# A change to a kernel

A Trainium2 kernel in raw Bass. Each change is traced through the code before it is run; then its result is given, and at the end why.

## The inputs

From the reference program:

~~~python
kernel_name = 'mk_lm_tower_d2_tok_ids256_r4_f3cadc'
~~~

The reference program's inputs, by name, type and shape:

~~~text
x: int32 [32, 512]
L0_tok_emb_table: float32 [25001, 64]
L0_tok_geo_table: float32 [25001, 64]
L0_tok_visit_table: float32 [25001, 24]
L0_tok_w_item: float32 [64, 64]
L0_tok_b_item: float32 [64]
L0_tok_w_geo: float32 [64, 64]
L0_tok_b_geo: float32 [64]
L0_tok_w_visit: float32 [24, 64]
L0_tok_b_visit: float32 [64]
L0_tok_w_fuse: float32 [192, 64]
L0_tok_b_fuse: float32 [64]
L0_tok_ln_gamma: float32 [64]
L0_tok_ln_beta: float32 [64]
L0_attn_ln1_g: float32 [64]
L0_attn_ln1_b: float32 [64]
L0_attn_mln_g: float32 [64]
L0_attn_mln_b: float32 [64]
L0_attn_w_in: float32 [64, 256]
L0_attn_conv_w: float32 [4, 128]
L0_attn_conv_b: float32 [128]
L0_attn_w_xproj: float32 [128, 100]
L0_attn_w_dt: float32 [4, 128]
L0_attn_b_dt: float32 [128]
L0_attn_A_log: float32 [128, 48]
L0_attn_D: float32 [128]
L0_attn_w_out: float32 [128, 64]
L0_attn_ln2_g: float32 [64]
L0_attn_ln2_b: float32 [64]
L0_attn_fc1_w: float32 [64, 128]
L0_attn_bn1_s: float32 [128]
L0_attn_bn1_b: float32 [128]
L0_attn_Wr: float32 [128, 128]
L0_attn_Wi: float32 [128, 128]
L0_attn_rb: float32 [128]
L0_attn_ib: float32 [128]
L0_attn_fc2_w: float32 [128, 64]
L0_attn_bn2_s: float32 [64]
L0_attn_bn2_b: float32 [64]
L0_ffn_sW1: float32 [64, 64]
L0_ffn_sb1: float32 [64]
L0_ffn_sW2: float32 [64, 128]
L0_ffn_sb2: float32 [128]
L0_ffn_sW3: float32 [128, 64]
L0_ffn_sb3: float32 [64]
L0_ffn_eW1: float32 [4, 64, 128]
L0_ffn_eb1: float32 [4, 128]
L0_ffn_eW2: float32 [4, 128, 64]
L0_ffn_eb2: float32 [4, 64]
L0_ffn_eW3: float32 [4, 64, 64]
L0_ffn_eb3: float32 [4, 64]
L0_ffn_gW: float32 [64, 4]
L0_ffn_gb: float32 [4]
L1_attn_edge_index: int32 [2, 16384]
L1_attn_edge_attr: float32 [16384, 3]
L1_attn_Wq: float32 [64, 64]
L1_attn_bq: float32 [64]
L1_attn_Wk: float32 [64, 64]
L1_attn_bk: float32 [64]
L1_attn_Wv: float32 [64, 64]
L1_attn_bv: float32 [64]
L1_attn_Wo: float32 [64, 64]
L1_attn_bo: float32 [64]
L1_attn_We: float32 [3, 8]
L1_attn_be: float32 [8]
L1_ffn_router_w: float32 [8, 64]
L1_ffn_w1: float32 [8, 64, 64]
L1_ffn_b1: float32 [8, 64]
L1_ffn_w2: float32 [8, 64, 64]
L1_ffn_b2: float32 [8, 64]
~~~

## The kernel

This version passes the check below. Parts that the changes do not touch are left out, as marked.

~~~python
from contextlib import ExitStack
import concourse.bass as bass
from concourse import mybir
F32 = mybir.dt.float32
BF16 = mybir.dt.bfloat16
I32 = mybir.dt.int32
ALU = mybir.AluOpType
ACT = mybir.ActivationFunctionType
AX = mybir.AxisListType
P = 128
SEQS, L, D = 32, 512, 64
C = L // P
G = SEQS * C
# ... lines 14 to 16 left out
DIN, DST, DTR = 128, 48, 4
CONV = 4
FD = 128
HEADS, HD = 8, 8
EDGES = 16384
E0, E1 = 4, 8
ds = bass.ds
class Count:
    def __init__(self, base=0):
        self.base, self.n = base, 0
    def up(self):
        self.n += 1
        return 1
    @property
    def value(self):
        return self.base + self.n
def past(n):
    return n + 1
def arm(nc, sems):
    with nc.Block() as block:
        @block.sync
        def _(sp):
            for s in sems:
                sp.sem_inc(s, 1)
# ... lines 41 to 46 left out
def rows3(tile, g0, n):
    return tile[:, ds(g0, n), :]
def layer_norm(nc, name, src, dst, eps, gamma=None, beta=None):
    W = 16
    steps = G // W
    with ExitStack() as ctx:
# ... lines 53 to 60 left out
        spread = ctx.enter_context(nc.semaphore(f"{name}_spread"))
        rooted = ctx.enter_context(nc.semaphore(f"{name}_rooted"))
        scaled = ctx.enter_context(nc.semaphore(f"{name}_scaled"))
        block = ctx.enter_context(nc.Block())
# ... lines 65 to 109 left out
        block = ctx.enter_context(nc.Block())
# ... lines 111 to 125 left out
def embed(nc, w, H):
    with ExitStack() as ctx:
        def sb(name, shape, dt=F32):
            return ctx.enter_context(nc.sbuf_tensor(name, shape, dt))
# ... lines 130 to 147 left out
        with ExitStack() as zero:
            zeroed = zero.enter_context(nc.semaphore("tok_zeroed"))
# ... lines 150 to 161 left out
        with ExitStack() as run:
            sems = []
            def sem(name):
                sems.append(run.enter_context(nc.semaphore(name)))
                return sems[-1]
# ... lines 167 to 171 left out
            passed, ids_ready, at_ready = sem("tok_passed"), sem("ids_ready"), sem("at_ready")
            gathered = w["gathered"][0:2]
            turned = [sem(f"turned{p}") for p in range(2)]
            emb_kept = [sem(f"emb_kept{p}") for p in range(2)]
            pair_copied, visit_copied = sem("pair_copied"), sem("visit_copied")
            projected, gelus, fused, stored = sem("projected"), sem("gelus"), sem("fused"), sem("stored")
            arm(nc, sems)
            block = run.enter_context(nc.Block())
            @block.gpsimd
            def _(pool):
                pool.wait_ge(ids_ready, past(1))
                with pool.Fori(0, SEQS // 2) as i:
                    for p in range(2):
                        b = i * 2 + p
                        pool.wait_ge(turned[p], past(i))
                        pool.wait_ge(emb_kept[p], past(i))
                        nc.gpsimd.tensor_copy(at[p][:], rows_at[:, ds(b * C, C)]).then_inc(at_ready, 1)
# ... lines 189 to 196 left out
            def _(pe):
                with pe.Fori(0, SEQS // 2) as i:
                    for p in range(2):
# ... lines 200 to 204 left out
                        for c in range(C):
                            nc.tensor.transpose(ps_pair[:, c * P:(c + 1) * P], rows[p][:, c, 0:P], w["ident"][:])
                        for c in range(C):
                            last = nc.tensor.transpose(ps_visit[:, c * P:(c + 1) * P], rows[p][:, c, P:ROW],
                                                       w["ident"][:])
                        last.then_inc(turned[p], 1)
# ... lines 211 to 214 left out
                        nc.tensor.matmul(ps_vh[:], w_visit[:], visitT[:], start=True, stop=True).then_inc(projected, 1)
# ... lines 216 to 225 left out
            def _(vec):
                vec.tensor_scalar(rows_at[:], ids[:], 0.0, float(ITEMS), ALU.max, ALU.min).then_inc(ids_ready, 1)
                vec.tensor_scalar(keep[:], ids[:], 0.0, 0.1, ALU.not_equal, ALU.mult).then_inc(ids_ready, 1)
                with vec.Fori(0, SEQS // 2) as i:
                    for p in range(2):
                        b = i * 2 + p
                        vec.wait_ge(turned[p], past(i + 1))
                        nc.vector.tensor_copy(pairT[:], ps_pair[:]).then_inc(pair_copied, 1)
                        nc.vector.tensor_copy(rows3(emb, b * C, C), rows[p][:, :, 0:D]).then_inc(emb_kept[p], 1)
            @block.scalar
            def _(act):
                with act.Fori(0, SEQS // 2) as i:
                    for p in range(2):
                        b = i * 2 + p
                        act.wait_ge(turned[p], past(i + 1))
                        nc.scalar.activation(visitT[:], ps_visit[:], ACT.Copy).then_inc(visit_copied, 1)
                        act.wait_ge(projected, past(b + 1))
                        act.wait_ge(fused, past(b))
                        nc.scalar.activation(pair_h[:], ps_ph[:], ACT.Gelu, bias=b_pair[:])
                        nc.scalar.activation(visit_h[0:D, :], ps_vh[:], ACT.Gelu, bias=b_visit[:]).then_inc(gelus, 1)
                        act.wait_ge(fused, past(b + 1))
                        act.sem_inc(passed, 1)
                        nc.scalar.activation(rows3(H, b * C, C), ps_fuse[:], ACT.Gelu).then_inc(stored, 1)
        layer_norm(nc, "tok_ln", H, H, 1e-5, gamma, beta)
        with ExitStack() as run:
            masked = run.enter_context(nc.semaphore("tok_masked"))
            block = run.enter_context(nc.Block())
            @block.vector
            def _(vec):
                W = 16
                with vec.Fori(0, G // W) as k:
                    vec.tensor_tensor(rows3(H, k * W, W), rows3(H, k * W, W),
                                      keep[:, ds(k * W, W)].unsqueeze(2).to_broadcast([P, W, D]),
                                      ALU.mult).then_inc(masked, 1)
                    vec.wait_ge(masked, k * 2 + 1)
                    vec.tensor_tensor(rows3(H, k * W, W), rows3(H, k * W, W), rows3(emb, k * W, W),
                                      ALU.add).then_inc(masked, 1)
def move(nc, name, dst, src):
    with ExitStack() as ctx:
        moved = ctx.enter_context(nc.semaphore(f"{name}_moved"))
        block = ctx.enter_context(nc.Block())
        @block.sync
        def _(sp):
            sp.dma_start(dst, src).then_inc(moved, 16)
            sp.wait_ge(moved, 16)
def clear(nc, name, tile):
    with ExitStack() as ctx:
        cleared = ctx.enter_context(nc.semaphore(f"{name}_cleared"))
        block = ctx.enter_context(nc.Block())
        @block.vector
        def _(vec):
            vec.memset(tile, 0.0).then_inc(cleared, 1)
def mamba_inputs(nc, w, H, X, scr):
    with ExitStack() as ctx:
        def sb(name, shape, dt=F32):
            return ctx.enter_context(nc.sbuf_tensor(name, shape, dt))
        T = sb("pre_T", [P, G, D])
        norms = [sb(f"pre_{n}", [P, D]) for n in ("g1", "b1", "g2", "b2")]
        w_in = sb("pre_w_in", [D, 2 * DIN])
        w_bc = sb("pre_w_bc", [DIN, 2 * DST])
        w_dtin = sb("pre_w_dtin", [DIN, DTR])
        w_dt = sb("pre_w_dt", [DTR, DIN])
        taps = sb("pre_taps", [DIN, CONV])
        conv_b = sb("pre_conv_b", [DIN, 1])
        dt_b = sb("pre_dt_b", [DIN, 1])
        load(nc, "pre_w", [
            (norms[0][:], spread_row(w["L0_attn_ln1_g"])), (norms[1][:], spread_row(w["L0_attn_ln1_b"])),
            (norms[2][:], spread_row(w["L0_attn_mln_g"])), (norms[3][:], spread_row(w["L0_attn_mln_b"])),
            (w_in[:], w["L0_attn_w_in"]), (w_bc[:], w["L0_attn_w_xproj"][:, DTR:]),
            (w_dtin[:], w["L0_attn_w_xproj"][:, 0:DTR]), (w_dt[:], w["L0_attn_w_dt"]),
            (taps[:], w["conv_taps"]), (conv_b[:], column(w["L0_attn_conv_b"])),
            (dt_b[:], column(w["L0_attn_b_dt"]))])
# ... lines 298 to 434 stand in the diff
ROUNDS = DST // NR
PAIRS = SEQS // 2
AHEAD = 8
LOG_EPS = -27.631021115928547
def selective_scan(nc, w, X, scr):
    with ExitStack() as ctx:
        def sb(name, shape, dt=F32):
            return ctx.enter_context(nc.sbuf_tensor(name, shape, dt))
        sems = []
        def sem(name):
            sems.append(ctx.enter_context(nc.semaphore(name)))
            return sems[-1]
        A = sb("A", [DIN, DST])
        skip = sb("skip", [DIN, 1])
        w_out = sb("w_out", [DIN, D])
        sel_f = sb("sel_f", [3 * NR, NR, P])
        sel = sb("sel", [3 * NR, NR, P], BF16)
        ones = sb("scan_ones", [P, L])
        bias = sb("scan_bias", [P, 1])
        load(nc, "scan_w", [(A[:], w["L0_attn_A_log"]), (skip[:], column(w["L0_attn_D"])),
                            (w_out[:], w["L0_attn_w_out"]), (sel_f[:], w["scan_select"])])
        T2 = 2 * L
        delta = [sb(f"delta{p}", [DIN, 2, L]) for p in range(2)]
        u = [sb(f"u{p}", [DIN, 2, L]) for p in range(2)]
        gate = sb("gate", [DIN, 2, L])
        bc = [sb(f"bc{p}", [3 * NR, 2 * ROUNDS, 2, L], BF16) for p in range(2)]
        du = sb("du", [DIN, 2, L])
        after = sb("after", [DIN, 2, L])
        GA = 3
        decay = [sb(f"decay{k}", [DIN, 2, L]) for k in range(2 * GA)]
        guard = [sb(f"guard{k}", [DIN, 2, L]) for k in range(2 * GA)]
        h = [sb(f"h{k}", [DIN, 2, L]) for k in range(2)]
        hg = [sb(f"hg{k}", [DIN, 2, L]) for k in range(3)]
        ch = [sb(f"ch{k}", [DIN, 2, L]) for k in range(2)]
        y = sb("y", [DIN, 2, L])
        ps_b = [ctx.enter_context(nc.psum_tensor(f"ps_b{k}", [DIN, 2, L], F32)) for k in range(2)]
        ps_c = ctx.enter_context(nc.psum_tensor("ps_c", [DIN, 2, L], F32))
        ps_y = ctx.enter_context(nc.psum_tensor("ps_y", [DIN, 2, L], F32))
        ps_o = ps_c[:, 0, :].rearrange("p (g d) -> p g d", d=D)
        passed, a_step = sem("scan_passed"), sem("a_step")
        loaded = [sem(f"scan_loaded{p}") for p in range(2)]
        gate_in = sem("gate_in")
        y_step = [sem(f"y_step{p}") for p in range(2)]
        prepared, b_ready, c_ready = sem("prepared"), sem("b_ready"), sem("c_ready")
        decayed, guarded, fed = sem("decayed"), sem("guarded"), sem("fed")
        scanned, multiplied, weighted, summed = sem("scanned"), sem("multiplied"), sem("weighted"), sem("h_summed")
        y_done, projected, added = sem("y_done"), sem("out_projected"), sem("x_added")
        arm(nc, sems)
        block = ctx.enter_context(nc.Block())
        def done(n):
            return past(n + (AHEAD + 1))
        LOADS = 2 + 6
        @block.sync
        def _(sp):
            with sp.Fori(0, PAIRS // 2) as i:
                for p in range(2):
                    pair = i * 2 + p
                    sp.wait_ge(y_step[p], past(i))
                    sp.dma_start(delta[p][:], scr["delta"][:, ds(pair * 2, 2), :]).then_inc(loaded[p], 16)
                    sp.dma_start(u[p][:], scr["u"][:, ds(pair * 2, 2), :]).then_inc(loaded[p], 16)
                    for part in range(3):
                        for half in range(2):
                            src = scr["bc"][half * DST:(half + 1) * DST, part, ds(pair * 2, 2), :]
                            sp.dma_start(bc[p][part * NR:(part + 1) * NR, half * ROUNDS:(half + 1) * ROUNDS],
# ... lines 499 to 501 left out
                    sp.dma_start(gate[:], scr["gate"][:, ds(pair * 2, 2), :]).then_inc(gate_in, 16)
        @block.tensor
        def _(pe):
            def spread(dst, p, r, j, half):
                for s in range(2):
                    last = nc.tensor.matmul(dst[:, s, :], sel[:, r, :], bc[p][:, ds(half * ROUNDS + j, 1), s, :],
# ... lines 508 to 513 left out
            with pe.Fori(0, PAIRS // 2) as i:
                for p in range(2):
                    pair = i * 2 + p
                    pe.wait_ge(loaded[p], past(i * (16 * LOADS) + 16 * LOADS))
                    def b_item(r, j):
                        pe.wait_ge(scanned, done(pair * DST + j * NR + r - 2))
                        pe.sem_inc(passed, 1)
                        spread(ps_b[r % 2], p, r, j, 0).then_inc(b_ready, 1)
                    def c_item(r, j):
                        n = pair * DST + j * NR + r
                        pe.wait_ge(weighted, done(n - 1))
                        pe.sem_inc(passed, 1)
                        spread(ps_c, p, r, j, 1).then_inc(c_ready, 1)
                    def y_item(r, j, first=False, final=False):
                        n = pair * DST + j * NR + r
                        pe.wait_ge(weighted, done(n))
                        for s in range(2):
                            last = nc.tensor.matmul(ps_y[:, s, :], w["ident"][:], ch[r % 2][:, s, :],
                                                    start=first, stop=final)
# ... lines 533 to 565 left out
                    last.then_inc(projected, 1)
        @block.scalar
        def _(act):
# ... lines 569 to 572 left out
            with act.Fori(0, PAIRS // 2) as i:
                for p in range(2):
# ... lines 575 to 577 left out
                    def round_(j):
                        for k in range(NR // GA):
                            for r in range(k * GA, k * GA + GA):
                                n = pair * DST + j * NR + r
                                act.wait_ge(scanned, done(n - 2 * GA))
                                act.sem_inc(passed, 1)
                                nc.scalar.activation(decay[r % (2 * GA)][:, :, 1:], delta[p][:, :, 1:], ACT.Exp,
                                                     scale=A[:, ds(j * NR + r, 1)]).then_inc(decayed, 1)
                            for r in range(k * GA, k * GA + GA):
                                n = pair * DST + j * NR + r
                                act.wait_ge(multiplied, done(n - 2 * GA))
                                act.sem_inc(passed, 1)
                                nc.scalar.activation(guard[r % (2 * GA)][:], after[:], ACT.Sigmoid,
                                                     scale=A[:, ds(j * NR + r, 1)],
                                                     bias=bias[:]).then_inc(guarded, 1)
# ... lines 593 to 595 left out
        def _(pool):
            pool.sem_inc(multiplied, AHEAD)
            with pool.Fori(0, PAIRS) as pair:
                with pool.Fori(0, ROUNDS) as j:
                    for r in range(NR):
                        n = pair * DST + j * NR + r
                        pool.wait_ge(guarded, done(n))
                        pool.wait_ge(weighted, done(n - 3))
                        pool.wait_ge(scanned, done(n))
                        nc.gpsimd.tensor_tensor(hg[r % 3][:], h[r % 2][:], guard[r % (2 * GA)][:],
                                                ALU.mult).then_inc(multiplied, 1)
# ... lines 607 to 673 left out
        block = ctx.enter_context(nc.Block())
# ... lines 675 to 680 left out
class Stage:
    def __init__(self, nc, ctx, name):
        self.nc, self.ctx, self.name, self.sems = nc, ctx, name, []
    def one(self, name, shape, dt=F32):
        return self.ctx.enter_context(self.nc.sbuf_tensor(f"{self.name}_{name}", shape, dt))
    def two(self, name, shape, dt=F32):
        return [self.one(f"{name}{p}", shape, dt) for p in range(2)]
    def bank(self, name, shape, dt=F32):
        return self.ctx.enter_context(self.nc.psum_tensor(f"{self.name}_{name}", shape, dt))
    def banks(self, name, shape, dt=F32):
        return [self.bank(f"{name}{p}", shape, dt) for p in range(2)]
    def counter(self, name):
        self.sems.append(self.ctx.enter_context(self.nc.semaphore(f"{self.name}_{name}")))
        return self.sems[-1]
    def counters(self, name):
        return [self.counter(f"{name}{p}") for p in range(2)]
    def block(self):
        arm(self.nc, self.sems)
        return self.ctx.enter_context(self.nc.Block())
class Slots:
    def __init__(self, unroll, first, start, stop, last):
        self.unroll, self.first, self.start, self.last = unroll, first, start, last
        self.turns = (stop - start) // unroll
    def run(self, eng, slot):
        for k in range(self.first, self.start):
            slot(0, k)
        with eng.Fori(0, self.turns) as i:
            for k in range(self.start, self.start + self.unroll):
                slot(i, k)
        for k in range(self.start + self.turns * self.unroll, self.last):
            slot(0, k)
    def live(self, i, k):
        return not isinstance(i, int) or 0 <= k < SEQS
    def before(self, i, k):
        return max(0, min(k, SEQS)) if isinstance(i, int) else i * self.unroll + k
    def through(self, i, k):
        return self.before(i, k + 1)
    def round_of(self, i, k):
        return i + k // self.unroll
def wait(eng, sem, n):
    if not isinstance(n, int) or n > 0:
        eng.wait_ge(sem, past(n))
def fourier_mixer(nc, w, H):
    with ExitStack() as ctx:
        s = Stage(nc, ctx, "fft")
        T = s.one("T", [P, G, D])
# ... lines 727 to 758 left out
        cur = s.two("cur", [P, C, D])
        ps_a, ps_b = s.banks("ps_a", [P, L]), s.banks("ps_b", [P, L])
        ps_c, ps_d = s.banks("ps_c", [P, C, FD]), s.banks("ps_d", [P, L])
        passed, ready = s.counter("passed"), s.counter("ready")
        cur_ready, turned, rowsT_ready = s.counters("cur_ready"), s.counters("turned"), s.counters("rowsT_ready")
# ... lines 764 to 767 left out
        block = s.block()
# ... lines 769 to 783 left out
                        last = nc.tensor.transpose(ps_a[p][0:D, c * P:(c + 1) * P], cur[p][:, c, :], w["ident"][:])
# ... lines 785 to 862 left out
def router(nc, w, name, T, xT, route_w, experts):
    with ExitStack() as ctx:
        s = Stage(nc, ctx, f"{name}_route")
        logits = route_w["logits"]
        cur = s.two("cur", [P, C, D])
# ... lines 868 to 870 left out
        passed, ready = s.counter("passed"), s.counter("ready")
        cur_ready, turned = s.counters("cur_ready"), s.counters("turned")
        kept, copied = s.counters("kept"), s.counters("copied")
        scored, saved = s.counters("scored"), s.counters("saved")
        block = s.block()
# ... lines 876 to 890 left out
                        last = nc.tensor.transpose(ps_t[p][:, c * P:(c + 1) * P], cur[p][:, c, :], w["ident"][:])
# ... lines 892 to 923 left out
        def sb(n, shape):
            return ctx.enter_context(nc.sbuf_tensor(f"{name}_{n}", shape, F32))
# ... lines 926 to 934 left out
        block = ctx.enter_context(nc.Block())
# ... lines 936 to 993 left out
GATE_ROWS = 2 * PART_ROW + E1
def gate_parts(nc, name, comb, parts, experts, ones):
    with ExitStack() as ctx:
        rest = ctx.enter_context(nc.sbuf_tensor(f"{name}_rest", [P, G, experts], F32))
        step = ctx.enter_context(nc.semaphore(f"{name}_step"))
        block = ctx.enter_context(nc.Block())
# ... lines 1000 to 1014 left out
def expert_ffn(nc, w, H):
    with ExitStack() as outer:
        xT = outer.enter_context(nc.sbuf_tensor("ffn_xT", [P, SEQS * L], F32))
        gates = outer.enter_context(nc.sbuf_tensor("ffn_gates", [P, G, GATE_ROWS], BF16))
        with ExitStack() as ctx:
            T = ctx.enter_context(nc.sbuf_tensor("ffn_T", [P, G, D], F32))
# ... lines 1021 to 1028 left out
        with ExitStack() as ctx:
# ... lines 1030 to 1054 left out
            cur = s.two("cur", [P, C, GATE_ROWS])
# ... lines 1056 to 1072 left out
            cur_ready, turned, gT_ready = s.counter("cur_ready"), s.counter("turned"), s.counter("gT_ready")
            first, first_act = s.counter("first"), s.counter("first_act")
            second, second_act = s.counter("second"), s.counter("second_act")
            spread, gated = s.counter("spread"), s.counter("gated")
# ... lines 1077 to 1079 left out
            pipe = Slots(2, -1, 2, SEQS - 1, SEQS + 1)
            live, before, through = pipe.live, pipe.before, pipe.through
            @block.gpsimd
            def _(pool):
                def slot(i, k):
                    if live(i, k + 1):
                        wait(pool, first, before(i, k) * N1)
                        nc.gpsimd.tensor_copy(x[(k + 1) % 2][:], xT[:, ds(before(i, k + 1) * L, L)]).then_inc(x_ready, 1)
                        wait(pool, turned, before(i, k))
                        nc.gpsimd.tensor_copy(cur[(k + 1) % 2][:], gates[:, ds(before(i, k + 1) * C, C), :]).then_inc(cur_ready, 1)
                pipe.run(pool, slot)
            @block.tensor
            def _(pe):
                def layer_1(i, k, n):
# ... lines 1094 to 1098 left out
                    for n in items:
                        up = slice(D, P) if n % 2 else slice(0, D)
# ... lines 1101 to 1126 left out
                        last = nc.tensor.transpose(ps_t[:, c * P:(c + 1) * P], cur[k % 2][:, c, :], w["ident"][:])
# ... lines 1128 to 1146 left out
                def slot(i, k):
# ... lines 1148 to 1178 left out
            def _(act):
                def act_1(i, k, n):
                    wait(act, first, before(i, k) * N1 + n + 1)
                    if n == E0:
                        to, bias = s1[k % 2][:], sb1[:]
                    else:
                        to, bias = h1[n % 2][n // 2][:], eb1[:, n:n + 1]
                    m = D if n == E0 else P
                    nc.scalar.activation(to, ps_1[(k * N1 + n) % 2][0:m, :], ACT.Relu, bias=bias).then_inc(first_act, 1)
                def act_2(i, k, n):
# ... lines 1189 to 1191 left out
                    to, bias = (h2[n][k % 2], eb2[:, n:n + 1]) if n < 2 else (s2[k % 2], sb2[:])
                    nc.scalar.activation(to[:], ps_2[(k * N2 + n) % 2][:], ACT.Relu, bias=bias).then_inc(second_act, 1)
                def slot(i, k):
                    if live(i, k):
                        act_1(i, k, 0)
                        act_1(i, k, 1)
                    if live(i, k - 1):
                        wait(act, halved, through(i, k - 1))
                        wait(act, out_done, before(i, k - 1))
                        nc.scalar.activation(halves[:], ps_e[:], ACT.Copy).then_inc(halves_ready, 1)
                    if live(i, k):
                        for step, n in ((act_1, 2), (act_1, 3), (act_2, 0), (act_1, E0), (act_2, 1), (act_2, 2)):
                            step(i, k, n)
                    if live(i, k + 1):
                        wait(act, gT_ready, through(i, k + 1))
                        wait(act, spread, before(i, k) * 2)
                        nc.scalar.activation(gb[(k + 1) % 2][:], gT[(k + 1) % 2][:], ACT.Copy).then_inc(gb_ready, 1)
                pipe.run(act, slot)
            @block.vector
            def _(vec):
                def gate(i, k, q):
# ... lines 1213 to 1215 left out
                def slot(i, k):
                    if live(i, k):
                        gate(i, k, 0)
                    if live(i, k + 1):
                        wait(vec, turned, through(i, k + 1))
                        wait(vec, halved, before(i, k))
                        nc.vector.tensor_copy(gT[(k + 1) % 2][:], ps_t[:]).then_inc(gT_ready, 1)
                    if live(i, k):
                        gate(i, k, 1)
                    if live(i, k - 1):
                        wait(vec, out_done, through(i, k - 1))
                        g0 = before(i, k - 1) * C
                        vec.tensor_tensor(rows3(H, g0, C), rows3(H, g0, C), ps_o[:], ALU.add).then_inc(added, 1)
                nc.vector.tensor_copy(pick_b[:], pick[:]).then_inc(ready, 1)
                pipe.run(vec, slot)
def edge_bias(nc, w, bias_scr):
    W = 2048
    steps = EDGES // W
    with ExitStack() as ctx:
# ... lines 1235 to 1241 left out
        last, found = s.one("last", [P, C]), s.one("found", [P, C])
# ... lines 1243 to 1245 left out
        value, term = s.one("value", [P, HEADS, C]), s.one("term", [P, HEADS, C])
        parts, rest = s.one("parts", [HEADS * C, 3, P], BF16), s.one("rest", [HEADS * C, P])
# ... lines 1248 to 1253 left out
        passed, made, used = s.counter("passed"), s.counter("made"), s.counters("used")
        fix_step = s.counter("fix_step")
        turned, high, rest_ready, mid = s.counter("turned"), s.counter("high"), s.counter("rest_ready"), s.counter("mid")
        gathered = w["gathered"][2]
        stored = s.counter("stored")
        block = s.block()
# ... lines 1260 to 1273 left out
        def _(vec):
            with vec.Fori(0, steps // 2) as i:
                for p in range(2):
# ... lines 1277 to 1285 left out
                    for c in range(C):
# ... lines 1287 to 1291 left out
                        if c % 2:
                            for q in range(2):
                                vec.wait_ge(matched[q], past(n + 1))
                                done = vec.tensor_reduce(last_of[:, ds(k * C + c - 1 + q, 1)], match[q][:], AX.X, ALU.max)
# ... lines 1296 to 1332 left out
            nc.tensor.transpose(ps_v[:], value[:].rearrange("p h c -> p (h c)"), w["ident"][:]).then_inc(turned, 1)
# ... lines 1334 to 1339 left out
PARTS = 3
# ... lines 1341 to 1344 left out
UNROLL = 4
def edge_attention(nc, w, H):
# ... lines 1347 to 1352 left out
    with ExitStack() as ctx:
        T = ctx.enter_context(nc.sbuf_tensor("attn_T", [P, G, D], F32))
        layer_norm(nc, "ln_a", H, T, 1e-5)
        move(nc, "attn_rows", rows_scr, T[:])
    with ExitStack() as ctx:
# ... lines 1358 to 1386 left out
        cur = s.one("cur", [P, C, D])
        parts, rest = s.one("parts", [P, PARTS, L], BF16), s.one("rest", [P, L])
# ... lines 1389 to 1398 left out
        ps_m = s.bank("ps_m", [P, L])
        passed, ready = s.counter("passed"), s.counter("ready")
# ... lines 1401 to 1403 left out
        turned, x_copied = s.counter("turned"), s.counter("x_copied")
# ... lines 1405 to 1413 left out
        block = ctx.enter_context(nc.Block())
# ... lines 1415 to 1417 left out
        pipe = Slots(UNROLL, -1, 4, SEQS - 2, SEQS + 4)
        live, before, through, round_of = pipe.live, pipe.before, pipe.through, pipe.round_of
# ... lines 1420 to 1492 left out
                    last = nc.tensor.transpose(ps_m[:, c * P:(c + 1) * P], o_rows[quad][:, c * P:(c + 1) * P], w["ident"][:])
# ... lines 1494 to 1511 left out
                            last = nc.tensor.transpose(ps_m[0:D, c * P:(c + 1) * P], cur[:, c, :], w["ident"][:])
# ... lines 1513 to 1522 left out
                        nc.tensor.transpose(ps_m[0:ROWS, 0:P], peaks[(k - 1) % UNROLL][:], w["ident"][:]).then_inc(pk_done, 1)
# ... lines 1524 to 1562 left out
            def slot(i, k):
                for step in range(STEPS):
                    if step == 4 and live(i, k + 1):
                        wait(act, qk_done, through(i, k + 1))
                        wait(act, qk_stored, before(i, k + 1) * (16 * STACK_DMAS))
                        nc.scalar.activation(parts[:, 0, :], ps_m[:], ACT.Copy).then_inc(qk_high, 1)
                    if step == 6 and live(i, k - 1):
                        wait(act, pk_done, through(i, k - 1))
                        wait(act, peak_stored, before(i, k - 1) * 16)
                        nc.scalar.activation(peak_parts[:, 0, :], ps_m[0:ROWS, 0:P], ACT.Copy, scale=-1.0).then_inc(pk_high, 1)
                    if step == 7 and live(i, k - 3):
                        copy_out(i, k - 3, 1)
                    if step == 15 and live(i, k - 2):
                        copy_out(i, k - 2, 0)
                    if live(i, k - 2):
                        n, h, c = step, step // 2 % QUAD, step % 2 * 2
                        quad = n // (COLS // 2)
                        wait(act, col_scored, before(i, k - 2) * COLS + n + 1)
                        if n % (COLS // 2) == 0:
                            wait(act, o_done, before(i, k - 2) * 2 + quad - 1)
                        nc.scalar.activation(probs[quad][:, h, c:c + 2, :], ps_col[n % 2][:], ACT.Exp).then_inc(powered, 1)
                    if step == 5 and live(i, k + 1):
                        wait(act, qk_rest, through(i, k + 1))
                        nc.scalar.activation(parts[:, 1, :], rest[:], ACT.Copy).then_inc(qk_mid, 1)
                    if step == 7 and live(i, k - 1):
                        wait(act, pk_rest, through(i, k - 1))
                        nc.scalar.activation(peak_parts[:, 1, :], peak_rest[:], ACT.Copy).then_inc(pk_mid, 1)
# ... lines 1590 to 1709 left out
                def slot(i, k):
                    if live(i, k + 1):
                        wait(pool, first, before(i, k) * pairs)
                        nc.gpsimd.tensor_copy(x[(k + 1) % 2][:], xT[:, ds(before(i, k + 1) * L, L)]).then_inc(x_ready, 1)
                        wait(pool, turned, before(i, k))
                        nc.gpsimd.tensor_copy(cur[(k + 1) % 2][:], gates[:, ds(before(i, k + 1) * C, C), :]).then_inc(cur_ready, 1)
# ... lines 1716 to 1739 left out
                        last = nc.tensor.transpose(ps_t[:, c * P:(c + 1) * P], cur[k % 2][:, c, :], w["ident"][:])
# ... lines 1741 to 1757 left out
                def slot(i, k):
                    if live(i, k):
                        first_layers(i, k, 0)
                        spread_gates(i, k, 0)
                    if live(i, k + 1):
                        turn_gates(i, k + 1, (0, 1))
                    if live(i, k):
                        spread_gates(i, k, 1)
                    if live(i, k - 1):
                        output_halves(i, k - 1)
                    if live(i, k + 1):
                        turn_gates(i, k + 1, (2, 3))
                    if live(i, k):
                        first_layers(i, k, 2)
                    if live(i, k - 1):
                        output(i, k - 1, 0)
                    if live(i, k):
                        spread_gates(i, k, 2)
                    if live(i, k - 1):
                        output(i, k - 1, 1)
                        output(i, k - 1, 2)
                    if live(i, k):
                        spread_gates(i, k, 3)
                    if live(i, k - 1):
                        output(i, k - 1, 3)
# ... lines 1783 to 1786 left out
                def slot(i, k):
                    for q in range(pairs):
                        if live(i, k):
                            wait(act, first, before(i, k) * pairs + q + 1)
                            if q == 0:
                                wait(act, gated, before(i, k - 1) * pairs)
                            nc.scalar.activation(h[q][k % 2][:], ps_1[q % 2][:], ACT.Gelu, bias=b1[:, q:q + 1]).then_inc(gelus, 1)
                        if q == 1 and live(i, k - 1):
                            wait(act, halved, through(i, k - 1))
                            wait(act, out_done, before(i, k - 1))
                            nc.scalar.activation(halves[:], ps_e[:], ACT.Copy).then_inc(halves_ready, 1)
                    if live(i, k + 1):
                        wait(act, gT_ready, through(i, k + 1))
                        wait(act, spread, before(i, k) * pairs)
                        nc.scalar.activation(gb[(k + 1) % 2][:], gT[(k + 1) % 2][:], ACT.Copy).then_inc(gb_ready, 1)
# ... lines 1802 to 1804 left out
                def slot(i, k):
                    if live(i, k):
                        for q in range(pairs):
                            wait(vec, spread, before(i, k) * pairs + q + 1)
                            wait(vec, gelus, before(i, k) * pairs + q + 1)
                            if q == 0:
                                wait(vec, halved, before(i, k - 1))
                            vec.tensor_tensor(hg[q][k % 2][:], h[q][k % 2][:], ps_g[q % 2][:], ALU.mult).then_inc(gated, 1)
                    if live(i, k + 1):
                        wait(vec, turned, through(i, k + 1))
                        wait(vec, halved, before(i, k))
                        nc.vector.tensor_copy(gT[(k + 1) % 2][:], ps_t[:]).then_inc(gT_ready, 1)
                    if live(i, k - 1):
                        wait(vec, out_done, through(i, k - 1))
                        g0 = before(i, k - 1) * C
                        vec.tensor_tensor(rows3(H, g0, C), rows3(H, g0, C), ps_o[:], ALU.add).then_inc(added, 1)
# ... lines 1821 to 1825 left out
        ident = ctx.enter_context(nc.sbuf_tensor("ident", [P, P], F32))
# ... lines 1827 to 1833 left out
        scr = {n: nc.dram_tensor(f"scratch_{n}", shape, dt).ap() for n, shape, dt in (
            ("H", (P, G, D), F32), ("gate", (DIN, SEQS, L), F32), ("u", (DIN, SEQS, L), F32),
            ("delta", (DIN, SEQS, L), F32), ("bc", (2 * DST, 3, SEQS, L), BF16))}
# ... lines 1837 to 1907 left out
~~~

## The check

Each version is built for the chip and then run in the instruction-level simulator with its race detector on. The run must end, and the outputs must be finite and agree with the reference within bounds. A version can fail by a data race, a semaphore race, a deadlock, NaN or inf, wrong values, a read of memory that it has not written, or a refusal by the build. The simulator fills memory that was never written with NaN and refuses most reads of bytes that still belong to an earlier tile.

## Change 1, to the kernel above

~~~diff
--- before.py
+++ after.py
@@ -298,137 +298,158 @@
         layer_norm(nc, "ln_x", H, X, 1e-5)
         layer_norm(nc, "ln_1", X, T, 1e-3, norms[0], norms[1])
         layer_norm(nc, "ln_2", T, T, 1e-3, norms[2], norms[3])
-        sems = []
-        def sem(name):
-            sems.append(ctx.enter_context(nc.semaphore(name)))
-            return sems[-1]
-        cur = [sb(f"pre_cur{p}", [P, C, D]) for p in range(2)]
-        mT = sb("pre_mT", [D, L])
-        conv = sb("pre_conv", [DIN, L])
-        u = [sb(f"pre_u{p}", [DIN, L]) for p in range(2)]
-        gate = [sb(f"pre_gate{p}", [DIN, L]) for p in range(2)]
-        delta = [sb(f"pre_delta{p}", [DIN, L]) for p in range(2)]
-        parts = [sb(f"pre_parts{p}", [2 * DST, 3, L], BF16) for p in range(2)]
-        rest = sb("pre_rest", [2 * DST, L])
-        dts = sb("pre_dts", [DTR, L])
-        size = sb("pre_size", [DIN, L])
-        soft = sb("pre_soft", [DIN, L])
-        ps_m = ctx.enter_context(nc.psum_tensor("ps_m", [D, L], F32))
-        ps_xm = ctx.enter_context(nc.psum_tensor("ps_xm", [DIN, L], F32))
-        ps_res = ctx.enter_context(nc.psum_tensor("ps_res", [DIN, L], F32))
-        ps_bc = ctx.enter_context(nc.psum_tensor("ps_bc", [2 * DST, L], F32))
-        ps_dt = ctx.enter_context(nc.psum_tensor("ps_dt", [DTR, L], F32))
-        ps_delta = ctx.enter_context(nc.psum_tensor("ps_delta", [DIN, L], F32))
-        cur_ready = [sem(f"pre_cur_ready{p}") for p in range(2)]
-        turned = [sem(f"pre_turned{p}") for p in range(2)]
-        passed, m_copied, projected, convolved = sem("pre_passed"), sem("pre_m_copied"), sem("pre_projected"), sem("pre_convolved")
-        tap_done, gated, u_ready = sem("pre_tap_done"), sem("pre_gated"), sem("pre_u_ready")
-        xdbl, dt_copied, dt_spread = sem("pre_xdbl"), sem("pre_dt_copied"), sem("pre_dt_spread")
-        soft_step, softened, delta_ready = sem("pre_soft_step"), sem("pre_softened"), sem("pre_delta_ready")
-        soft_max = sem("pre_soft_max")
-        high, mid, split, rest_ready = sem("pre_high"), sem("pre_mid"), sem("pre_split"), sem("pre_rest_ready")
-        saved = [sem(f"pre_saved{p}") for p in range(2)]
-        arm(nc, sems)
-        block = ctx.enter_context(nc.Block())
+        s = Stage(nc, ctx, "pre")
+        cur = s.two("cur", [P, C, D])
+        mT = s.one("mT", [D, L])
+        conv = s.one("conv", [DIN, L])
+        u, gate, delta = s.two("u", [DIN, L]), s.two("gate", [DIN, L]), s.two("delta", [DIN, L])
+        parts = s.two("parts", [2 * DST, 3, L], BF16)
+        rest, dts = s.one("rest", [2 * DST, L]), s.one("dts", [DTR, L])
+        size, soft = s.one("size", [DIN, L]), s.one("soft", [DIN, L])
+        ps_m = s.bank("ps_m", [D, L])
+        ps_xm, ps_res = s.banks("ps_xm", [DIN, L]), s.bank("ps_res", [DIN, L])
+        ps_bc, ps_dt, ps_delta = s.bank("ps_bc", [2 * DST, L]), s.bank("ps_dt", [DTR, L]), s.bank("ps_delta", [DIN, L])
+        passed, cur_ready, turned, m_copied = (s.counter(n) for n in ("passed", "cur_ready", "turned", "m_copied"))
+        projected, tap_done, convolved = s.counter("projected"), s.counter("tap_done"), s.counter("convolved")
+        gated, u_ready, xdbl, dt_copied = (s.counter(n) for n in ("gated", "u_ready", "xdbl", "dt_copied"))
+        dt_spread, soft_step, softened = s.counter("dt_spread"), s.counter("soft_step"), s.counter("softened")
+        soft_max, delta_ready = s.counter("soft_max"), s.counter("delta_ready")
+        high, rest_ready, mid, split = (s.counter(n) for n in ("high", "rest_ready", "mid", "split"))
+        saved = s.counters("saved")
+        block = s.block()
         SAVES = 4
+        pipe = Slots(2, -1, 2, SEQS - 1, SEQS + 1)
+        live, before, through = pipe.live, pipe.before, pipe.through
+        def is_saved(eng, i, k):
+            wait(eng, saved[k % 2], pipe.round_of(i, k) * (16 * SAVES))
         @block.gpsimd
         def _(pool):
-            with pool.Fori(0, SEQS // 2) as i:
-                for p in range(2):
-                    pool.wait_ge(turned[p], past(i))
-                    nc.gpsimd.tensor_copy(cur[p][:], rows3(T, (i * 2 + p) * C, C)).then_inc(cur_ready[p], 1)
+            def slot(i, k):
+                if live(i, k + 1):
+                    wait(pool, turned, before(i, k))
+                    nc.gpsimd.tensor_copy(cur[(k + 1) % 2][:], rows3(T, before(i, k + 1) * C, C)).then_inc(cur_ready, 1)
+            pipe.run(pool, slot)
         @block.tensor
         def _(pe):
-            with pe.Fori(0, SEQS // 2) as i:
-                for p in range(2):
-                    b = i * 2 + p
-                    pe.wait_ge(cur_ready[p], past(i + 1))
-                    pe.wait_ge(m_copied, past(b))
+            def slot(i, k):
+                if live(i, k + 1):
+                    wait(pe, cur_ready, through(i, k + 1))
+                    wait(pe, m_copied, before(i, k + 1))
                     pe.sem_inc(passed, 1)
                     for c in range(C):
-                        last = nc.tensor.transpose(ps_m[:, c * P:(c + 1) * P], cur[p][:, c, :], w["ident"][:])
-                    last.then_inc(turned[p], 1)
-                    pe.wait_ge(m_copied, past(b + 1))
-                    pe.wait_ge(convolved, past(b))
-                    pe.wait_ge(gated, past(b))
-                    nc.tensor.matmul(ps_xm[:], w_in[:, 0:DIN], mT[:], start=True, stop=True)
+                        last = nc.tensor.transpose(ps_m[:, c * P:(c + 1) * P], cur[(k + 1) % 2][:, c, :], w["ident"][:])
+                    last.then_inc(turned, 1)
+                if live(i, k - 1):
+                    wait(pe, dt_copied, through(i, k - 1))
+                    wait(pe, delta_ready, before(i, k - 1))
+                    pe.sem_inc(passed, 1)
+                    nc.tensor.matmul(ps_delta[:], w_dt[:], dts[:], start=True, stop=True).then_inc(dt_spread, 1)
+                if live(i, k + 1):
+                    wait(pe, m_copied, through(i, k + 1))
+                    wait(pe, convolved, before(i, k))
+                    wait(pe, gated, before(i, k + 1))
+                    pe.sem_inc(passed, 1)
+                    nc.tensor.matmul(ps_xm[(k + 1) % 2][:], w_in[:, 0:DIN], mT[:], start=True, stop=True)
                     nc.tensor.matmul(ps_res[:], w_in[:, DIN:], mT[:], start=True, stop=True).then_inc(projected, 1)
-                    pe.wait_ge(u_ready, past(b + 1))
-                    pe.wait_ge(dt_copied, past(b))
-                    pe.wait_ge(split, past(b))
-                    nc.tensor.matmul(ps_dt[:], w_dtin[:], u[p][:], start=True, stop=True)
-                    nc.tensor.matmul(ps_bc[:], w_bc[:], u[p][:], start=True, stop=True).then_inc(xdbl, 1)
-                    pe.wait_ge(dt_copied, past(b + 1))
-                    pe.wait_ge(delta_ready, past(b))
-                    nc.tensor.matmul(ps_delta[:], w_dt[:], dts[:], start=True, stop=True).then_inc(dt_spread, 1)
+                if live(i, k):
+                    wait(pe, u_ready, through(i, k))
+                    wait(pe, dt_copied, before(i, k))
+                    wait(pe, rest_ready, before(i, k))
+                    pe.sem_inc(passed, 1)
+                    nc.tensor.matmul(ps_dt[:], w_dtin[:], u[k % 2][:], start=True, stop=True)
+                    nc.tensor.matmul(ps_bc[:], w_bc[:], u[k % 2][:], start=True, stop=True).then_inc(xdbl, 1)
+            pipe.run(pe, slot)
         @block.vector
         def _(vec):
-            with vec.Fori(0, SEQS // 2) as i:
-                for p in range(2):
-                    b = i * 2 + p
-                    vec.wait_ge(turned[p], past(i + 1))
+            def convolve(i, k):
+                wait(vec, projected, through(i, k))
+                wait(vec, u_ready, before(i, k))
+                step = Count(before(i, k) * (CONV - 1))
+                xm = ps_xm[k % 2]
+                vec.tensor_scalar(conv[:], xm[:], taps[:, CONV - 1:CONV], None, ALU.mult).then_inc(tap_done, step.up())
+                for tap in range(CONV - 2, -1, -1):
+                    lag = CONV - 1 - tap
+                    wait(vec, tap_done, step.value)
+                    done = vec.scalar_tensor_tensor(conv[:, lag:], xm[:, 0:L - lag], taps[:, tap:tap + 1],
+                                                    conv[:, lag:], ALU.mult, ALU.add)
+                    if tap:
+                        done.then_inc(tap_done, step.up())
+                    else:
+                        done.then_inc(convolved, 1)
+            def slot(i, k):
+                if live(i, k + 1):
+                    wait(vec, turned, through(i, k + 1))
+                    wait(vec, projected, before(i, k + 1))
                     nc.vector.tensor_copy(mT[:], ps_m[:]).then_inc(m_copied, 1)
-                    vec.wait_ge(projected, past(b + 1))
-                    vec.wait_ge(u_ready, past(b))
-                    step = Count(b * (CONV - 1))
-                    vec.tensor_scalar(conv[:], ps_xm[:], taps[:, CONV - 1:CONV], None,
-                                      ALU.mult).then_inc(tap_done, step.up())
-                    for k in range(CONV - 2, -1, -1):
-                        lag = CONV - 1 - k
-                        vec.wait_ge(tap_done, past(step.value))
-                        done = vec.scalar_tensor_tensor(conv[:, lag:], ps_xm[:, 0:L - lag], taps[:, k:k + 1],
-                                                        conv[:, lag:], ALU.mult, ALU.add)
-                        if k:
-                            done.then_inc(tap_done, step.up())
-                        else:
-                            done.then_inc(convolved, 1)
-                    vec.wait_ge(xdbl, past(b + 1))
+                if live(i, k):
+                    convolve(i, k)
+                if live(i, k - 1):
+                    p = (k - 1) % 2
+                    wait(vec, high, through(i, k - 1))
+                    vec.tensor_tensor(rest[:], ps_bc[:], parts[p][:, 0, :], ALU.subtract).then_inc(rest_ready, 1)
+                    wait(vec, softened, before(i, k - 1))
+                    wait(vec, dt_spread, through(i, k - 1))
+                    wait(vec, delta_ready, before(i, k - 1))
+                    wait(vec, soft_step, before(i, k - 1) * 2 + 1)
+                    vec.tensor_scalar(size[:], ps_delta[:], dt_b[:], 0.0, ALU.add, ALU.max).then_inc(soft_max, 1)
+                    wait(vec, mid, through(i, k - 1))
+                    vec.tensor_tensor(parts[p][:, 2, :], rest[:], parts[p][:, 1, :], ALU.subtract).then_inc(split, 1)
+                if live(i, k):
+                    wait(vec, xdbl, through(i, k))
+                    wait(vec, dt_spread, before(i, k))
                     nc.vector.tensor_copy(dts[:], ps_dt[:]).then_inc(dt_copied, 1)
-                    vec.wait_ge(high, past(b + 1))
-                    vec.tensor_tensor(rest[:], ps_bc[:], parts[p][:, 0, :], ALU.subtract).then_inc(rest_ready, 1)
-                    vec.wait_ge(mid, past(b + 1))
-                    vec.tensor_tensor(parts[p][:, 2, :], rest[:], parts[p][:, 1, :], ALU.subtract).then_inc(split, 1)
-                    vec.wait_ge(softened, past(b + 1))
-                    vec.wait_ge(saved[p], past(i * (16 * SAVES)))
-                    vec.tensor_scalar(size[:], ps_delta[:], dt_b[:], 0.0, ALU.add, ALU.max).then_inc(soft_max, 1)
-                    vec.wait_ge(soft_max, past(b + 1))
+                if live(i, k - 1):
+                    wait(vec, softened, through(i, k - 1))
+                    wait(vec, soft_max, through(i, k - 1))
+                    is_saved(vec, i, k - 1)
                     vec.tensor_tensor(delta[p][:], size[:], soft[:], ALU.add).then_inc(delta_ready, 1)
+            pipe.run(vec, slot)
         @block.scalar
         def _(act):
-            with act.Fori(0, SEQS // 2) as i:
-                for p in range(2):
-                    b = i * 2 + p
-                    act.wait_ge(projected, past(b + 1))
-                    act.wait_ge(saved[p], past(i * (16 * SAVES)))
-                    nc.scalar.activation(gate[p][:], ps_res[:], ACT.Silu).then_inc(gated, 1)
-                    act.wait_ge(convolved, past(b + 1))
-                    nc.scalar.activation(u[p][:], conv[:], ACT.Silu, bias=conv_b[:]).then_inc(u_ready, 1)
-                    act.wait_ge(xdbl, past(b + 1))
-                    nc.scalar.activation(parts[p][:, 0, :], ps_bc[:], ACT.Copy).then_inc(high, 1)
-                    act.wait_ge(rest_ready, past(b + 1))
-                    nc.scalar.activation(parts[p][:, 1, :], rest[:], ACT.Copy).then_inc(mid, 1)
-                    act.wait_ge(dt_spread, past(b + 1))
-                    act.wait_ge(delta_ready, past(b))
-                    step = Count(b * 2)
+            def slot(i, k):
+                if live(i, k - 1):
+                    q = (k - 1) % 2
+                    wait(act, xdbl, through(i, k - 1))
+                    is_saved(act, i, k - 1)
+                    nc.scalar.activation(parts[q][:, 0, :], ps_bc[:], ACT.Copy).then_inc(high, 1)
+                if live(i, k):
+                    wait(act, projected, through(i, k))
+                    is_saved(act, i, k)
+                    nc.scalar.activation(gate[k % 2][:], ps_res[:], ACT.Silu).then_inc(gated, 1)
+                    wait(act, convolved, through(i, k))
+                    wait(act, xdbl, before(i, k - 1))
+                    nc.scalar.activation(u[k % 2][:], conv[:], ACT.Silu, bias=conv_b[:]).then_inc(u_ready, 1)
+                if live(i, k - 1):
+                    wait(act, rest_ready, through(i, k - 1))
+                    nc.scalar.activation(parts[q][:, 1, :], rest[:], ACT.Copy).then_inc(mid, 1)
+                    wait(act, dt_spread, through(i, k - 1))
+                    wait(act, delta_ready, before(i, k - 1))
+                    step = Count(before(i, k - 1) * 2)
                     nc.scalar.activation(soft[:], ps_delta[:], ACT.Abs, bias=dt_b[:]).then_inc(soft_step, step.up())
-                    act.wait_ge(soft_step, past(step.value))
+                    wait(act, soft_step, step.value)
                     nc.scalar.activation(soft[:], soft[:], ACT.Exp, scale=-1.0).then_inc(soft_step, step.up())
-                    act.wait_ge(soft_step, past(step.value))
+                    wait(act, soft_step, step.value)
                     nc.scalar.activation(soft[:], soft[:], ACT.Ln, bias=1.0).then_inc(softened, 1)
+            pipe.run(act, slot)
         @block.sync
         def _(sp):
-            with sp.Fori(0, SEQS // 2) as i:
-                for p in range(2):
-                    b = i * 2 + p
-                    sp.wait_ge(gated, past(b + 1))
-                    sp.dma_start(scr["gate"][:, ds(b, 1), :], gate[p][:].unsqueeze(1)).then_inc(saved[p], 16)
-                    sp.wait_ge(u_ready, past(b + 1))
-                    sp.dma_start(scr["u"][:, ds(b, 1), :], u[p][:].unsqueeze(1)).then_inc(saved[p], 16)
-                    sp.wait_ge(split, past(b + 1))
+            def slot(i, k):
+                if live(i, k):
+                    wait(sp, gated, through(i, k))
                     sp.sem_inc(passed, 1)
-                    sp.dma_start(scr["bc"][:, :, ds(b, 1), :], parts[p][:].unsqueeze(2)).then_inc(saved[p], 16)
-                    sp.wait_ge(delta_ready, past(b + 1))
-                    sp.dma_start(scr["delta"][:, ds(b, 1), :], delta[p][:].unsqueeze(1)).then_inc(saved[p], 16)
+                    sp.dma_start(scr["gate"][:, ds(before(i, k), 1), :], gate[k % 2][:].unsqueeze(1)).then_inc(saved[k % 2], 16)
+                    wait(sp, u_ready, through(i, k))
+                    sp.sem_inc(passed, 1)
+                    sp.dma_start(scr["u"][:, ds(before(i, k), 1), :], u[k % 2][:].unsqueeze(1)).then_inc(saved[k % 2], 16)
+                if live(i, k - 1):
+                    p = (k - 1) % 2
+                    wait(sp, split, through(i, k - 1))
+                    sp.sem_inc(passed, 1)
+                    sp.dma_start(scr["bc"][:, :, ds(before(i, k - 1), 1), :], parts[p][:].unsqueeze(2)).then_inc(saved[p], 16)
+                    wait(sp, delta_ready, through(i, k - 1))
+                    sp.sem_inc(passed, 1)
+                    sp.dma_start(scr["delta"][:, ds(before(i, k - 1), 1), :], delta[p][:].unsqueeze(1)).then_inc(saved[p], 16)
+            pipe.run(sp, slot)
             for p in range(2):
                 sp.wait_ge(saved[p], past(16 * SAVES * (SEQS // 2)))
 NR = 12
~~~

### Trace

1. Hunks, in order.
   - Allocation: `Stage(nc, ctx, "pre")` replaces the hand lists. Buffer shapes are kept and `ps_xm` becomes two banks. `cur_ready` and `turned` become single counters, while `saved` stays a pair.
   - Driver: `Slots(2, -1, 2, SEQS - 1, SEQS + 1)`, and `is_saved` on `saved[k % 2]`.
   - Pool: copies item k+1 into `cur`.
   - Tensor: transpose k+1, `ps_delta` k-1, projection k+1, `ps_dt`/`ps_bc` k.
   - Vector: `mT` k+1, conv k, `rest`/`size`/`split` k-1, `dts` k, `delta` k-1.
   - Scalar: `high` k-1, `gate`/`u` k, `mid`/`soft` k-1.
   - Sync: gate/u saves k, bc/delta saves k-1.

2. Space and names. Each SBUF tile keeps its shape and dtype; `parts` passes BF16 through `two`. A [128, 512] fp32 PSUM tile is one 2 KiB bank: ps_m 1, ps_xm 2, ps_res 1, ps_bc 1, ps_dt 1, ps_delta 1, which makes 7 of 8. Names such as `pre_conv` and `pre_conv_b` stay distinct. `Stage`, `Slots` and `wait` stand later in the module but are only looked up at call time. `p` and `q` are set under the same `live(i, k - 1)` that guards their later uses.

3. Slots by hand. `turns = (31 - 2) // 2 = 14`. The prologue is k=-1, 0, 1; the loop covers items 2 to 29; the tail is 30, 31, 32. Slot -1 has only k+1=0 live, and slot 32 only k-1=31. In the loop, k-1 spans 1..28 and k+1 spans 3..30, so every item gets each stage once. `round_of(i, 1)` is i for item 2i+1, and `round_of(i, 2)` is i+1 for item 2i+2; both equal item // 2. At i=0, a wait on register value 0 asks for 1, which `arm` supplies.

4. `cur` and `ps_m`. Pool waits `turned` for `before(i, k)`, so items up to k-1 are turned; slot parity (k+1)%2 was last item k-1. PE waits `cur_ready` through k+1 and `m_copied` for k+1 items, so `ps_m` is free. Vector's `mT` copy waits `projected, before(i, k + 1)`, so items up to k no longer read `mT`. Closed.

5. `ps_xm` and `ps_res`. Could projection k+1 overwrite something conv k still reads? Conv k uses bank k%2 and the write goes to (k+1)%2, last used by k-1; `wait(pe, convolved, before(i, k))` covers k-1. The one `ps_res` bank held item k, and `wait(pe, gated, before(i, k + 1))` covers it.

6. Conv counters. Each item raises `tap_done` three times, the base is `before(i, k) * 3`, and the waits are base+1, +2, +3. Item 0 waits 2, 3, 4 after arming; item 31 has base 93. The final tap raises `convolved` after waiting for all its predecessors. Overwriting `conv` waits `u_ready` for items below k.

7. `ps_bc` and `parts`. The old PE wait on `split` is now `rest_ready, before(i, k)`. `split` reads only `rest` and `parts`, not `ps_bc`; `rest` itself waits `high`, so both bank readers are finished. Act and Vector reads of this bank are serial.

   Dropping `split` raises a question: can `rest` for k-1 be written while `split` of k-2 still reads it? Both are on Vector, and between them stands convolve k, whose `wait(vec, tap_done, step.value)` is met only by an instruction queued behind that `split`. The Trainium skill (the PSUM page) calls VectorE's queue strict FIFO, and its VectorE page has the next operation, if it is held, start after the pipe empties. Act's `mid` read of k-2 was waited for directly by Vector before `split` k-2. Closed.

8. `ps_delta`, `size`, `soft`. `size` now runs before `softened`. Does it read the bank beside Act's Abs? The PSUM page of the Trainium skill says ScalarE and VectorE reads of one bank and quadrant collide. The line `wait(vec, soft_step, before(i, k - 1) * 2 + 1)` lets Abs of the same item finish first: for item 0, value 1 plus arming; for item 31, 63 plus arming. Exp then works on `soft` alone. PE refills the bank after `delta_ready` for items up to k-2, and delta k-2 itself follows both readers. `size` is overwritten after the same `delta_ready`, and so is `soft` on Act. The final add waits `softened` and `soft_max` through k-1.

9. `u`, `dts`, `ps_dt`. `u[k % 2]` was read by PE for k-2; `wait(act, xdbl, before(i, k - 1))` covers it, and `is_saved(act, i, k)` covers its DMA. `dts` k waits `dt_spread, before(i, k)`. The next `ps_dt` matmul waits `dt_copied, before(i, k)`.

10. `saved` as a semaphore. Four DMAs of 16 per item make 64 per round. Gate k waits 64*(k//2) before any save of item k can be issued, since the gate save waits `gated`. So all earlier-round increments land before newer ones begin. Vector's and `high`'s later `is_saved` for k-1 may see gate and u saves of k-1 already counted, but those were issued only after Act saw the full older round, so the threshold cannot be met by a mix. `delta[p]` and `parts[q]` are therefore free. The final wait is 16 rounds of 64 per parity, matching 16 items each.

11. Deadlock, middle slot k=10. PE turns 11, then needs dt_copied 9 and delta_ready 8, both from Vector slot 9. Projection 11 needs m_copied 11 (Vector's first step, after turned 11), convolved 9 and gated 10. Act gets to gate 10 after high 9, with saves of 8 complete; Sync issues the bc and delta ones in its slot 9. Vector runs conv 10, then rest 9 (high 9 given), then waits on Abs 9. Act reaches Abs after u 10 (conv 10 given) and mid 9 (rest 9 given), with dt_spread 9 issued by PE earlier in the slot. PE's xdbl 10 needs u 10, rest 9 and dt_copied 9. Then dts 10 and delta 9 follow, and Sync saves bc 9 and delta 9. No wait points to a later step of its own chain. From slot -1, slot 0 needs only item 0 stages; slot 32 needs xdbl 31 and dt_copied 31 from slot 31.

12. Operands and fences. Every matmul keeps its shapes, each within one bank, and Vector's two-input reads take only one PSUM tensor. Each PE group now has `pe.sem_inc(passed, 1)` after its waits, as do Sync's DMAs; nobody waits on `passed`, so mixed increments are harmless.

13. Weighing. No fault was found. The riskiest access is the early `size` read of `ps_delta` beside Act's Abs, closed by the `soft_step` wait; next is `rest` without `split`, closed by queue order and the `tap_done` waits. The forecast is a pass.

Verdict before the run: it passes the check (chance of passing: 90 in 100).

### Result

The version failed with a data race.

~~~text
RaceCondition: Single-core race (core 0)
WRITE(pre_rest) without proper synchronization with prior op READ(pre_rest) which is DVE instruction #578, but this WRITE is only synchronized with DVE instructions through #577.
Prior Instruction I-1473 : DVE TensorTensor wait:S[pre_mid]>=32 out=[dt.bfloat16@pre_parts0_set+1024:[[1536, 96], [1, 512]]] in=[dt.float32@pre_rest_set:[[512, 96], [1, 512]], dt.bfloat16@pre_parts0_set+512:[[1536, 96], [1, 512]]] op=AluOpType.subtract  update:S[pre_split]++1
Current Instruction I-1482 : DVE TensorTensor wait:S[pre_high]>=33 out=[dt.float32@pre_rest_set:[[512, 96], [1, 512]]] in=[dt.float32@pre_ps_bc_set:[[512, 96], [1, 512]], dt.bfloat16@pre_parts1_set:[[1536, 96], [1, 512]]] op=AluOpType.subtract  update:S[pre_rest_ready]++1
~~~

## Trying a fix

The prior read is `split` of item 30: it waits `pre_mid` >= 32, which is `past(31)`, and fills `pre_parts0`. The racing write is `rest` of item 31, with `pre_high` >= 33. Both instructions are on Vector, #578 being `split`. Step 7 relied on convolve k between them, but slot 32 has `live(i, k)` false, so no convolve and no `tap_done` wait runs there. The last wait of slot 31 on Vector's own work is `soft_max` for item 30, which reaches only `size`, #577, issued just before `split`. Moving the stages of k-1 into `Slots` set it off; the old `soft_max` wait stood behind `split`. A repair can make `rest` wait for `split` of every earlier item. Directly before that write is the narrowest place, and serves every slot.

~~~diff
--- before.py
+++ after.py
@@ -387,4 +387,5 @@
                     p = (k - 1) % 2
                     wait(vec, high, through(i, k - 1))
+                    wait(vec, split, before(i, k - 1))
                     vec.tensor_tensor(rest[:], ps_bc[:], parts[p][:, 0, :], ALU.subtract).then_inc(rest_ready, 1)
                     wait(vec, softened, before(i, k - 1))
~~~

For item 31 the new wait asks `split` for 31 items, 32 with arming, which `split` of item 30 supplies, so its read of `rest` is over. Item 0 skips the wait. Vector issued the awaited `split` one slot earlier, so no deadlock arises, and the next increment follows this wait. In slot 32 the writes of `size`, `soft` and `delta` have waits of their own. A fault hidden near the tail is the remaining risk, a small one. Chance of passing: 93 in 100.

The patched version passed the check.

The pass confirms that ordering `rest` behind the earlier `split` closes the reported race, and it shows no second fault; the patched version was not run on a chip. The patch cures the fault and gives up no stage of the change: where convolve runs, its `tap_done` waits already give this order. Restoring PE's wait on `split` before the `xdbl` matmuls would be another place, untried and holding PE too.

## Why change 1 failed

The message supplies the rule: Vector queue order alone does not order this pair, so it takes a wait that reaches `split` itself or a compute instruction queued behind it, or an explicit drain. Before the change `soft_max` did so, as did PE's `split` wait through `high`.

On a chip (not run) harm is unlikely: the Trainium skill gives VectorE a strict FIFO and a pipe drain, and two instructions lie between.

The trace in hindsight. Step 7 asked exactly the right question and closed it wrongly: "between them stands convolve k, whose `wait(vec, tap_done, step.value)` is met only by an instruction queued behind that `split`." That was assumed for every slot, though step 3 had already set down that slot 32 has only k-1=31 live. Running the Vector slot at k=32 would have left `wait(vec, high, through(i, k - 1))` as the only new wait before the write.

The fallback to FIFO and the drain was no substitute under this checker. Step 13 repeats the error by naming queue order as a closing reason; the patched version has a wait there instead.

The kernel before the change had a further protection: each item's convolution, with its `tap_done` waits, stood between the earlier item's `split` and its own `rest`. The change also moved `size` ahead of `split`, which the trace did not weigh for `rest`.

To carry over. When a software pipeline replaces a wait and another stage's waits are to order buffer reuse in its place, recheck every slot, in the prologue and the epilogue, where that stage is not live. Do not let Vector's queue order stand in for the missing wait under this checker.
